# Transformer layer: grouped-query causal attention followed by a gated feed-forward block

A Trainium2 kernel in raw Bass, and a series of changes to it. Each change is traced through the code, then its result is given.

The kernel runs one transformer layer in raw engine programs for the sync, GPSIMD, scalar, vector and tensor queues, ordered by explicit semaphores. Matmul operands, apart from the warm-up and the transposes, are split into a high and a low part, and `product` sums three matmuls per term. Attention walks steps (j, i) of head and query tile: a first head, a loop over `GROUPS - 1` groups of four heads, and the last three heads; `extras` says which projection, V transpose or "pv" unit the tensor engine adds at each step. These units alternate between ACC banks 0 and 2, and `Tally` turns their running counts into semaphore thresholds, adding `PER` times the group number inside the loop. The feed-forward part then reuses some of the same buffers.

## The inputs

The reference program's inputs, by name, type and shape:

~~~text
L0_attn_x: float32 [1, 1024, 512]
L0_attn_wq: float32 [512, 4096]
L0_attn_wk: float32 [512, 1024]
L0_attn_wv: float32 [512, 1024]
L0_attn_wo: float32 [4096, 512]
L0_ffn_ln_w: float32 [512]
L0_ffn_gate_w: float32 [1792, 512]
L0_ffn_up_w: float32 [1792, 512]
L0_ffn_down_w: float32 [512, 1792]
~~~

## The kernel

This version passes the check below. Parts that the changes do not touch are left out, as marked.

~~~python
from contextlib import ExitStack
import concourse.bass as bass
from concourse import mybir
F32 = mybir.dt.float32
F32R = mybir.dt.float32r
BF16 = mybir.dt.bfloat16
ALU = mybir.AluOpType
ACT = mybir.ActivationFunctionType
AX = mybir.AxisListType
P = 128
HEADS, KV_HEADS, HD = 32, 8, 128
T, HID, INTER = 1024, 512, 1792
REP = HEADS // KV_HEADS
NT = T // P
NC = HID // P
HALF = T // 2
HT = NT // 2
GROUPS = KV_HEADS
PAIRS = INTER // (2 * P)
LN_EPS = 1e-5
RMS_EPS = 1e-5
SCALAR_TILES = NT - 1
EARLY_TILES = 2
WARM_UP = 9
MASKED = 3.0e38
QB = P // 4
PITCH = (4, 7)
UNITS = (16, 29)
SENT = ((0, 1), (2, 3), (4, 5), (6,), (7,))
ADDS_BEFORE = 2
KV_AT = {(2, 2): ("k", 0), (3, 2): ("k", 1), (3, 6): ("v", 0), (4, 2): ("v", 1)}
class Tally:
    PER = {
        "tile": REP * NT,
        "head": REP, "pt0": REP * 2, "pt1": REP * 3,
        "x": REP * 4 + 6,
        "copy": REP * 2 + 4,
        "split": REP * 2 + 2,
        "y": REP * NT,
        "rope": REP * 2 + 2,
# ... lines 41 to 47 left out
    def __init__(self):
        self.n = dict.fromkeys(self.PER, 0)
        self.marks = {}
        self.group = 0
    def __getitem__(self, kind):
        return self.n[kind] + self.PER[kind] * self.group
    def at(self, kind, local):
        return local + self.PER[kind] * self.group
    def mark(self, name, kind):
        self.marks[name] = (kind, self.n[kind])
    def marked(self, name):
        return self.at(*self.marks[name])
    def add(self, kind, count=1):
        self.n[kind] += count
    def enter(self, group):
        self.group = group
    def leave(self, iterations):
        self.group = 0
        for kind, per in self.PER.items():
            self.n[kind] += per * (iterations - 1)
        for name, (kind, local) in self.marks.items():
            self.marks[name] = (kind, local + self.PER[kind] * (iterations - 1))
def products(kind, half):
    return {"pv": HT * (half + 1), "vt": HT}.get(kind, NC)
def extras(j, i, last=False):
    heads = REP if last else 2 * REP
    if i == 0 and j + 1 < heads:
        return [("q", 0, j + 1, 0, NC)]
    if i == 5 and j + 1 < heads:
        return [("q", 1, j + 1, 0, NC)]
    if (j, i) in KV_AT and not last:
        return [KV_AT[j, i] + (REP, 0, NC)]
    if i == 3 and j > 0:
        return [("pv", 1, j - 1, 0, HT)]
    if i == 4:
        return [("pv", 1, j - 1, HT, NT)] * (j > 0) + [("vt", h, j, 0, HT) for h in range(2)] * (j % REP == 0)
    if i == 7:
        return [("pv", 0, j, 0, HT)]
    return []
def row_tiles(j, i):
    return {1: [0, 1, 2], 2: [3], 6: [4, 5], 7: [6, 7]}.get(i, []) if j > 0 else []
def finished(j, i, last=False):
    return [(kind, half, head) for kind, half, head, _, end in extras(j, i, last) if end == products(kind, half)]
HIGH_AT = ((3, 0), (5, 0), (7, 0), (0, 1), (1, 1))
LOW_AT = {0: (2, 3), 1: (4,)}
ROPE_STEPS = {"sum": 2, "high": 3, "low": 4}
def ropes_due(stage, j, i, last=False):
    def projected(ago):
        jj, ii = divmod(j * NT + i - ago, NT)
        return [unit for unit in (finished(jj, ii, last) if jj >= 0 else []) if unit[0] in "qk"]
    before = sum(len(projected(later)) for later in range(1, ROPE_STEPS[stage]))
    return [unit + (before, before + len(projected(0))) for unit in projected(ROPE_STEPS[stage])]
FIRST_HEAD = [(0, i) for i in range(NT)]
LOOP_STEPS = [(j, i) for j in range(1, REP + 1) for i in range(NT)]
LAST_STEPS = [(j, i) for j in range(1, REP) for i in range(NT)]
X_PARTS = [(0, 0, 1), (0, 1, 2), (0, 2, NC), (1, 0, 2), (1, 2, NC)]
START = [("q", 0), ("k", 0), ("q", 1), ("k", 1), ("v", 0), ("v", 1)]
def score_chunks(i):
    width = P * (i + 1)
    if width <= 512:
        return [(0, 0, width)]
    return [(0, 0, width // 2), (512, width // 2, width // 2)]
def layer_kernel(nc, x, x_t, wq, wk, wv, wo, ln_w, gate_t, up_t, down_t, cos_t, sin_t, out):
    x_v = x.rearrange("b (i p) d -> p (b i) d", p=P)
# ... lines 112 to 120 left out
    with ExitStack() as ctx:
        def sb(name, shape, dt=F32):
            return ctx.enter_context(nc.sbuf_tensor(name, [P] + shape, dt))
        def sem(name):
            return ctx.enter_context(nc.semaphore(name))
# ... lines 126 to 152 left out
        def flat(tensor):
            dims = "abc"[:len(tensor.shape) - 1]
            return tensor[:] if len(dims) == 1 else tensor[:].rearrange(f"p {' '.join(dims)} -> p ({' '.join(dims)})")
        def part(tensor, at, shape):
            size = shape[0] * shape[1]
            return flat(tensor)[:, at:at + size].rearrange("p (a b) -> p a b", b=shape[1])
# ... lines 159 to 167 left out
        S = ctx.enter_context(nc.psum_tensor("S", [P, 2, T], F32))
        ACC = ctx.enter_context(nc.psum_tensor("ACC", [P, 4, HALF], F32))
        xbank = [[S[:, c // 2, (c % 2) * HALF:(c % 2 + 1) * HALF] for c in range(NC)],
                 [ACC[:, c] for c in range(NC)]]
        def of_tiles(tensor, tiles, key=None):
            half, first, count = tiles[0] // HT, tiles[0] % HT, len(tiles)
            units = tensor[half][:].rearrange("p a (n i) -> p a n i", i=QB)
            if key is not None:
                at = first * PITCH[half] + key
                return units[:, :, at:at + (count - 1) * PITCH[half] + 1:PITCH[half], :]
            rows, at = tiles[-1] + 1, first * PITCH[half]
            if count == 1:
                return units[:, :, at:at + rows, :].rearrange("p a r i -> p a (r i)")
            whole = units[:, :, at:at + count * PITCH[half], :].rearrange("p a (u r) i -> p a u (r i)", u=count)
            return whole[:, :, :, 0:rows * QB]
        def by_query(tensor, half):
            return tensor[:, half * HALF:(half + 1) * HALF].rearrange("p (u a i) -> p a u i", u=HT, a=4)
        def by_block(bank):
            return ACC[:, bank].rearrange("p (a u i) -> p a u i", a=4, u=HT)
# ... lines 187 to 235 left out
        def _(sp):
# ... lines 237 to 246 left out
            def load_wq(h):
                sp.wait_ge(wq_done, h)
                sp.dma_start(wq_raw[:], wq_v[:, :, bass.ds(h * HD, HD)]).then_inc(wq_in, 16)
            def load_wo(h, before, count):
                sp.wait_ge(before, count)
                wo_rows = wo[bass.ds(h * HD, HD), :].rearrange("p (c n) -> p c n", c=NC)
                sp.dma_start(wkvo_raw[:], wo_rows).then_inc(wo_in, 16)
# ... lines 254 to 261 left out
            def turn_over(k):
                half, tiles = SENT[k][0] // HT, SENT[k]
                cols = slice(tiles[0] % HT * PITCH[half] * QB, (tiles[-1] % HT * PITCH[half] + tiles[-1] + 1) * QB)
                for a in range(4):
                    src = turned[half][a * QB:(a + 1) * QB, :, cols]
                    sp.dma_start(PT_lo[half][:, a, cols].bitcast(F32), src).then_inc(pt_in[k], 16)
            def step(j, i, last=False):
                n.add("tile")
                for k, tiles in enumerate(SENT):
                    if tiles[-1] == i:
                        sp.wait_ge(turn_done, n["tile"])
                        turn_over(k)
                for kind, half, _ in finished(j, i, last):
                    n.add("x")
                    if kind in "qk":
                        rotate()
                    n.add("copy", kind == "v")
# ... lines 279 to 282 left out
                n.add("copy", kind == "v")
                if u == 0:
                    load_wq(1)
            load_wq(2)
            sp.wait_ge(xt_lo_done, 2 * NC)
            sp.dma_start(y[:], x_v).then_inc(x_in, 16)
            for j, i in FIRST_HEAD:
                if i == 5:
                    load_wo(0, wkv_done, 2)
                step(j, i)
                if i == 1:
                    with nc.allow_non_contiguous_dma(reason="512 words, once"):
                        sp.dma_start(ln_w_sb[:], ln_w_v).then_inc(ln_w_in, 16)
            with sp.Fori(0, GROUPS - 1) as g:
                n.enter(g)
                for j, i in LOOP_STEPS:
                    if i == 1 and j in (1, 3):
                        sp.wait_ge(wo_done, g * REP + j)
                        w_v = wk_v if j == 1 else wv_v
                        sp.dma_start(wkvo_raw[:], w_v[:, :, bass.ds(g * HD + HD, HD)]).then_inc(wkv_in, 16)
                    if i == 0:
                        load_wq(g * REP + (j + 2))
# ... lines 305 to 308 left out
            for j, i in LAST_STEPS:
# ... lines 310 to 314 left out
                if (j, i) == (REP - 1, 5):
                    sp.wait_ge(pt_in[0], HEADS * 64)
                    sp.wait_ge(pt_in[1], HEADS * 64)
                    sp.dma_start(gate_raw, gate_v[:, :, 0:2 * P]).then_inc(gate_in, 16)
                    sp.wait_ge(rope_sum_done, n["rope"])
                    sp.dma_start(up_raw, up_v[:, :, 0:2 * P]).then_inc(up_in, 16)
            def load_gate_up(p):
# ... lines 322 to 325 left out
            def load_down(p):
                sp.dma_start(down_raw, down_v[:, bass.ds(p * 2, 2), :]).then_inc(down_in, 16)
            sp.wait_ge(turn_done, HEADS * NT)
            load_down(0)
            load_gate_up(1)
# ... lines 331 to 341 left out
        def _(pool):
# ... lines 343 to 353 left out
            def split(kind, raw, hi, lo, arrived, done, both=False):
                if both:
                    pool.wait_ge(arrived, n[kind] * 16 + 16)
                    nc.gpsimd.tensor_tensor(hi, raw, zero[:, 0:1].to_broadcast([P, NC * HD]), ALU.add).then_inc(w_hi_done, 1)
                pool.wait_ge(w_hi_done, n["wq"] + n["wo"] + n["wkv"] + 1)
                nc.gpsimd.tensor_tensor(lo, raw, hi.bitcast(F32), ALU.subtract).then_inc(done, 1)
                n.add(kind)
            def split_wq(both=False):
                split("wq", flat(wq_raw), flat(wq_hi), flat(wq_lo), wq_in, wq_done, both)
            def split_wkv(first=False, both=False):
                hi, lo = (wo_hi[:, 1], wo_lo[:, 1]) if first else (flat(wkv_hi), flat(wkv_lo))
                split("wkv", flat(wkvo_raw), hi, lo, wkv_in, wkv_done, both)
            def split_wo():
                slot = n.n["wo"] % 2
                split("wo", flat(wkvo_raw), wo_hi[:, slot], wo_lo[:, slot], wo_in, wo_done)
            def rope_sum(half, ago):
                r, cols = (n.n["rope"] - 1 - ago) % 2, slice(half * HALF, (half + 1) * HALF)
                n.add(f"rot{r}")
                pool.wait_ge(rot_in[r], n[f"rot{r}"] * 32)
                nc.gpsimd.tensor_tensor(qk_raw[:, r], qk_raw[:, r], cos_sb[:, cols], ALU.mult).then_inc(product_done, 1)
                nc.gpsimd.tensor_tensor(rope_s[:, r], rope_s[:, r], sin_sb[:, cols], ALU.mult).then_inc(product_done, 1)
                n.add("product", 2)
                pool.wait_ge(product_done, n["product"])
                nc.gpsimd.tensor_tensor(qk_raw[:, r], qk_raw[:, r], rope_s[:, r], ALU.add).then_inc(rope_sum_done, 1)
            def rope_low(hi, lo, ago=0):
                r = (n.n["rope"] - 1 - ago) % 2
                pool.wait_ge(rope_hi_done, n["rope"] - ago)
                nc.gpsimd.tensor_tensor(lo, qk_raw[:, r], hi.bitcast(F32), ALU.subtract).then_inc(rope_lo_done, 1)
            def k_half(a, slot, half):
                return a[:, bass.ds(slot, 1), half * HALF:(half + 1) * HALF].rearrange("p a b -> p (a b)")
            def qk_halves(kind, half, head, k_slot):
                if kind == "q":
                    return [a[:, half * HALF:(half + 1) * HALF] for a in (Q_hi, Q_lo)]
                return [k_half(a, k_slot, half) for a in (K_hi, K_lo)]
            def pt_low(k):
                pool.wait_ge(pt_hi_done[0], n["pt0"] + 1)
                lo, hi = of_tiles(PT_lo, SENT[k]), of_tiles(PT_hi, SENT[k])
                nc.gpsimd.tensor_tensor(lo, lo.bitcast(F32), hi.bitcast(F32), ALU.subtract).then_inc(pt_lo_done[0], 1)
                n.add("pt0")
            def step(j, i, k_slot, last=False):
                if i == 4 and not last and j in (1, 3):
                    split_wkv()
                for _, half, _, later, _ in ropes_due("sum", j, i, last):
                    rope_sum(half, later)
                for kind, half, head, later, _ in ropes_due("low", j, i, last):
                    rope_low(*qk_halves(kind, half, head, k_slot), later)
                if i == 4:
                    pt_low(0)
                if i == 7:
                    split_wo()
                if i == 6:
                    if not (last and j >= REP - 2):
                        split_wq()
                    pt_low(1)
                for kind, half, head in finished(j, i, last):
                    n.add("rope", kind in "qk")
                    n.add("copy", kind in "qkv")
            pool.wait_ge(wq_done, 1)
            n.add("wq")
            split_wkv(both=True)
            split_wkv(first=True, both=True)
            pool.wait_ge(x_done, 3)
            split_wq(both=True)
            pool.wait_ge(cos_in, 16)
            pool.wait_ge(sin_in, 16)
            pool.wait_ge(rope_lo_done, 4)
            n.add("copy", len(START))
            n.add("rope", 4)
# ... lines 422 to 439 left out
            def weight_low(number, raw, w):
                pool.wait_ge(fw_hi_done, number + 1)
                nc.gpsimd.tensor_tensor(w[1], raw, w[0].bitcast(F32), ALU.subtract).then_inc(fw_lo_done, 1)
            def pair(p, last=False):
                for u in range(4):
                    act_low(u, p * 4 + (u + 1))
# ... lines 446 to 456 left out
        def _(act_e):
            n = Tally()
            def exponent(j, i):
                slot, at = n.n["tile"] % 2, n.n["tile"] % 4
                act_e.wait_ge(max_done, n["tile"] + 1)
                if n.n["tile"] >= 2:
                    act_e.wait_ge(turn_done, n["tile"] - 1)
                width = P * (i + 1)
                src, dst = S[:, slot, 0:width], probs[:, slot, 0:width]
                if width > 512:
                    src = S[:, slot].rearrange("p (a b) -> p a b", a=2)[:, :, 0:width // 2]
                    dst = dst.rearrange("p (a b) -> p a b", a=2)
                nc.scalar.activation(dst, src, ACT.Exp, bias=neg_max[:, at:at + 1], scale=-1.0,
                                     accum_out=row_sum[:, j % 2, i:i + 1]).then_inc(exp_done, 1)
                n.add("tile")
            def pt_high(k, head):
                act_e.wait_ge(pt_in[k], head * 64 + 64)
                nc.scalar.activation(of_tiles(PT_hi, SENT[k]), of_tiles(PT_lo, SENT[k]).bitcast(F32),
                                     ACT.Copy).then_inc(pt_hi_done[SENT[k][0] // HT], 1)
            def weight_hi(kind, hi, raw, arrived):
                act_e.wait_ge(arrived, n[kind] * 16 + 16)
                nc.scalar.activation(hi, raw, ACT.Copy).then_inc(w_hi_done, 1)
                n.add(kind)
            def rope_high(hi, ago=0, summed=qk_raw):
                act_e.wait_ge(rope_sum_done, n["rope"] - ago)
                nc.scalar.activation(hi, summed[:, (n.n["rope"] - 1 - ago) % 2], ACT.Copy).then_inc(rope_hi_done, 1)
            def copy_out(kind, half, start=False):
                act_e.wait_ge(x_done, n["x"] + 1)
                dst, src = qk_raw[:, n.n["rope"] % 2], ACC[:, n.n["x"] % 2 * 2]
                if kind == "v":
                    dst = V_stage[:, half * HALF:(half + 1) * HALF].rearrange("p (k i b) -> p k b i", k=HT, b=4)
                    src = src.rearrange("p (k b i) -> p k b i", k=HT, b=4)
                if kind in "qk" and n.n["rope"] >= 2:
                    act_e.wait_ge(rope_sum_done if start else rope_lo_done, n["rope"] - 1)
                nc.scalar.activation(dst, src, ACT.Copy,
                                     scale=-1.0 if kind == "q" else 1.0).then_inc(copy_done, 1)
                n.add("rope", kind in "qk")
                n.add("x")
            def split_high(kind, half):
                act_e.wait_ge(x_done, n["x"] + 1)
                bank = n.n["x"] % 2 * 2
                if kind == "pv":
                    dst, src = by_query(O_hi, half), by_block(bank)
                else:
                    dst, src = V_hi[:, half * HT:(half + 1) * HT, :].rearrange("p a b -> p (a b)"), ACC[:, bank]
                nc.scalar.activation(dst, src, ACT.Copy).then_inc(split_hi_done, 1)
                n.add("x")
            def step(j, i, k_slot, last=False):
                if not (last and (j, i) == LAST_STEPS[-1]):
                    exponent(j + (i + 1) // NT, (i + 1) % NT)
                for kind, half, head in finished(j, i, last):
                    if kind in "qkv":
                        copy_out(kind, half)
                    else:
                        split_high(kind, half)
                for k, (step_of, ago) in enumerate(HIGH_AT):
                    if i == step_of and j >= ago:
                        pt_high(k, n["head"] - ago)
                if i == 3 and not last and j in (1, 3):
                    weight_hi("wkv", flat(wkv_hi), flat(wkvo_raw), wkv_in)
                if i == 7:
                    weight_hi("wo", wo_hi[:, n.n["wo"] % 2], flat(wkvo_raw), wo_in)
                if i == 5 and not (last and j >= REP - 2):
                    weight_hi("wq", flat(wq_hi), flat(wq_raw), wq_in)
                n.add("head", i == NT - 1)
                for kind, half, head, _, later in ropes_due("high", j, i, last):
                    cols = slice(half * HALF, (half + 1) * HALF)
                    hi = Q_hi[:, cols] if kind == "q" else \
                        K_hi[:, bass.ds(k_slot, 1), cols].rearrange("p a b -> p (a b)")
                    rope_high(hi, later)
            def xT_high(half, count, banks, scale=False):
                for c in range(NC):
                    act_e.wait_ge(xt_done, count + c + 1)
                    nc.scalar.activation(xT_hi[:, c, half * HALF:(half + 1) * HALF], banks[c], ACT.Copy,
                                         scale=ln_w_sb[:, c:c + 1] if scale else 1.0).then_inc(xt_hi_done, 1)
            act_e.wait_ge(wq_in, 16)
            nc.scalar.activation(wq_hi[:], wq_raw[:], ACT.Copy).then_inc(w_hi_done, 1)
            for arrived, (half, begin, end) in zip(x_t_in, X_PARTS):
                act_e.wait_ge(arrived, 16)
                for c in range(begin, end):
                    cols = slice(half * HALF, (half + 1) * HALF)
                    nc.scalar.activation(xT_hi[:, c, cols], xT_raw[:, c, cols], ACT.Copy).then_inc(xt_hi_done, 1)
            def start_high(u, ago):
                kind, half = START[u]
                cols = slice(half * HALF, (half + 1) * HALF)
                rope_high(Q_hi[:, cols] if kind == "q" else K_hi[:, 0, cols], ago, start_c)
# ... lines 543 to 560 left out
            def deviation(cols, squares, eps, scale):
                nc.scalar.activation(spread[:, cols], squares, ACT.Sqrt, bias=eps[:], scale=scale).then_inc(std_done, 1)
            def layer_deviation(half):
                act_e.wait_ge(var_done, (half + 1) * HT)
                cols = slice(half * HT, (half + 1) * HT)
                deviation(cols, mean_var[:, cols, 1], eps_ln, 1.0)
            def rms_deviation(half):
                for t in range(half * HT, (half + 1) * HT):
                    act_e.wait_ge(ln_done, t + 1)
                    if t >= 2:
                        act_e.wait_ge(sq_done, t - 1)
                    nc.scalar.activation(V_stage[:, t % 2 * HID:(t % 2 + 1) * HID], y[:, t, :], ACT.Square,
                                         accum_out=sum_sq[:, t:t + 1]).then_inc(sq_done, 1)
                act_e.wait_ge(sq_done, (half + 1) * HT)
                cols = slice(half * HT, (half + 1) * HT)
                deviation(cols, sum_sq[:, cols], eps_rms, 1.0 / HID)
            def weight_high(p, which):
                raw, w = ((gate_raw, gT), (up_raw, uT), (down_raw, dT))[which]
                act_e.wait_ge((gate_in, up_in, down_in)[which], p * 16 + 16)
                nc.scalar.activation(w[0], raw, ACT.Copy).then_inc(fw_hi_done, 1)
            def silu(p, u):
                act_e.wait_ge(gu_done, p * 4 + (u + 1))
                nc.scalar.activation(qk_raw[:, u % 2], S[:, u % 2, 0:HALF], ACT.Silu).then_inc(silu_done, 1)
            def act_high(p, u):
                half, i2 = divmod(u, 2)
                act_e.wait_ge(prod_done, p * 4 + (u + 1))
                cols = slice(half * HALF, (half + 1) * HALF)
                nc.scalar.activation(act[0][:, i2, cols], rope_s[:, u % 2], ACT.Copy).then_inc(act_hi_done, 1)
            def pair(p, first=False, last=False):
                for u in range(4):
                    silu(p, u)
# ... lines 592 to 595 left out
                        if not first:
                            act_e.wait_ge(y_done, p * NT + y_base)
                        weight_high(p, 2)
                if not last:
                    weight_high(p + 1, 0)
                    weight_high(p + 1, 1)
            y_base = HEADS * NT
            act_e.wait_ge(eps_done, 1)
            nc.scalar.activation(table_scratch[:], eps_ln[:], ACT.Sqrt)
            pt_high(3, HEADS - 1)
            pt_high(4, HEADS - 1)
            layer_deviation(0)
            split_high("pv", 1)
            rms_deviation(0)
            weight_high(0, 0)
            weight_high(0, 1)
            act_e.wait_ge(ln_w_in, 16)
            xT_high(0, 0, xbank[0], scale=True)
            layer_deviation(1)
            rms_deviation(1)
# ... lines 616 to 619 left out
            def normalise(t):
                act_e.wait_ge(shift_done, t + 1)
                nc.scalar.activation(y[:, t, :], y[:, t, :], ACT.Identity, bias=shift[:, t:t + 1],
                                     scale=inv_spread[:, t:t + 1]).then_inc(out_ready, 1)
# ... lines 624 to 629 left out
        def _(dve):
            n = Tally()
            def maximum(i):
                slot, at = n.n["tile"] % 2, n.n["tile"] % 4
                dve.wait_ge(score_done, n["tile"] + 1)
                dve.sem_inc(scores_seen, 1)
                width = P * (i + 1)
                src = S[:, slot, 0:width]
                if width > 512:
                    src = S[:, slot].rearrange("p (a b) -> p a b", a=2)[:, :, 0:width // 2]
                bias = mask[:, T - width:T]
                if width > 512:
                    bias = bias.rearrange("p (a b) -> p a b", a=2)
                nc.vector.tensor_tensor_reduce(src, src, bias, scale=1.0, scalar=MASKED, op0=ALU.add, op1=ALU.min,
                                               accum_out=neg_max[:, at:at + 1]).then_inc(max_done, 1)
                n.add("tile")
            def turn(i, tile):
                dve.wait_ge(exp_done, n.at("tile", tile + 1))
                half, u = divmod(i, HT)
                dst = turned[half][:, :, u * PITCH[half] * QB:(u * PITCH[half] + i + 1) * QB]
                src = probs[:, tile % 2, 0:(i + 1) * P]
                nc.vector.transpose(dst.rearrange("p b (r i) -> p r b i", i=QB),
                                    src.rearrange("p (r b i) -> p r b i", b=4, i=QB)).then_inc(turn_done, 1)
            def pt_low(k):
                dve.wait_ge(pt_hi_done[1], n["pt1"] + 1)
                lo, hi = of_tiles(PT_lo, SENT[k]), of_tiles(PT_hi, SENT[k])
                nc.vector.tensor_tensor(lo, lo.bitcast(F32), hi.bitcast(F32), ALU.subtract).then_inc(pt_lo_done[1], 1)
                n.add("pt1")
# ... lines 658 to 663 left out
            def start_rope(k, meanwhile=None):
# ... lines 665 to 667 left out
                if k >= 2:
                    dve.wait_ge(rope_lo_done, k - 1)
                nc.vector.tensor_tensor(start_c[:, r], qk_raw[:, r], cos_sb[:, cols], ALU.mult).then_inc(start_product_done, 1)
                if k >= 1:
# ... lines 672 to 677 left out
                nc.vector.tensor_tensor(start_c[:, r], start_c[:, r], rope_s[:, r], ALU.add).then_inc(rope_sum_done, 1)
            def split_low(kind, half, head):
                dve.wait_ge(split_hi_done, n["split"] + 1)
                bank = n.n["x"] % 2 * 2
                if kind == "pv":
                    (hi, lo), src = [by_query(a, half) for a in (O_hi, O_lo)], by_block(bank)
                else:
                    hi, lo = [a[:, half * HT:(half + 1) * HT, :].rearrange("p a b -> p (a b)") for a in (V_hi, V_lo)]
                    src = ACC[:, bank]
                nc.vector.tensor_tensor(lo, src, hi.bitcast(F32), ALU.subtract).then_inc(split_done, 1)
                n.add("x")
                n.add("split")
                if kind == "pv":
                    reciprocals(head, half)
            def reciprocals(head, half):
                rows = slice(half * HT, (half + 1) * HT)
                nc.vector.reciprocal(row_rcp[:, head % 2, rows], row_sum[:, head % 2, rows]).then_inc(rcp_done, 1)
                n.add("recip")
            def add_rows(t, head):
                dve.wait_ge(y_done, n["y"] + 1)
                dve.wait_ge(rcp_done, n["recip"])
                nc.vector.scalar_tensor_tensor(out=y[:, t, :], in0=ACC[:, 1 + n.n["y"] % 2 * 2],
                                               scalar=row_rcp[:, head % 2, t:t + 1], in1=y[:, t, :],
                                               op0=ALU.mult, op1=ALU.add).then_inc(y_free, 1)
                n.add("y")
            def step(j, i, last=False):
                tile = n.n["tile"] - 1
                if not (last and (j, i) == LAST_STEPS[-1]):
                    maximum((i + 1) % NT)
                turn(i, tile)
                for k in LOW_AT.get(i, ()) if j > 0 else ():
                    pt_low(k)
                for kind, half, head in finished(j, i, last):
                    if kind in ("pv", "vt"):
                        split_low(kind, half, head)
                    else:
                        n.add("x")
                for t in row_tiles(j, i):
                    add_rows(t, j - 1)
            nc.vector.memset(eps_ln[:], LN_EPS).then_inc(eps_done, 1)
            dve.wait_ge(w_hi_done, 1)
            nc.vector.tensor_tensor(wq_lo[:], wq_raw[:], wq_hi[:].bitcast(F32), ALU.subtract).then_inc(wq_done, 1)
            for half in range(2):
                for c in range(NC):
                    dve.wait_ge(xt_hi_done, half * NC + c + 1)
                    cols = slice(half * HALF, (half + 1) * HALF)
                    nc.vector.tensor_tensor(xT_lo[:, c, cols], xT_raw[:, c, cols], xT_hi[:, c, cols].bitcast(F32),
                                            ALU.subtract).then_inc(xt_lo_done, 1)
# ... lines 726 to 731 left out
            start_low(3)
            dve.wait_ge(copy_done, len(START))
            nc.vector.memset(eps_rms[:], RMS_EPS).then_inc(y_free, ADDS_BEFORE)
            n.add("x", len(START))
# ... lines 736 to 743 left out
            for j, i in LAST_STEPS:
                step(j, i, last=True)
            def product(p, u, first=False):
                dve.wait_ge(silu_done, p * 4 + (u + 1))
                if u >= 2 or not first:
# ... lines 749 to 751 left out
            def down_add(p, t):
                dve.wait_ge(y_done, p * NT + (y_base + t + 1))
                nc.vector.tensor_tensor(y[:, t, :], ACC[:, t % HT], y[:, t, :], ALU.add).then_inc(y_free, 1)
# ... lines 755 to 759 left out
            def statistics(t, rows_done):
                dve.wait_ge(y_free, rows_done + ADDS_BEFORE)
                nc.vector.bn_stats(stats[:, t, :], y[:, t, :]).then_inc(stats_done, 1)
# ... lines 763 to 775 left out
            def layer_norm(t):
                return nc.vector.tensor_scalar(y[:, t, :], y[:, t, :], mean_var[:, t, 0:1], inv_spread[:, t:t + 1],
                                               ALU.subtract, ALU.mult)
            def rms_norm(t):
                nc.vector.tensor_scalar(nx[t], y[:, t, :], inv_spread[:, t:t + 1], None, ALU.mult).then_inc(nx_done, 1)
            def xT_low(half):
                for c in range(NC):
                    dve.wait_ge(xt_hi_done, (2 + half) * NC + c + 1)
                    cols = slice(half * HALF, (half + 1) * HALF)
                    nc.vector.scalar_tensor_tensor(out=xT_lo[:, c, cols], in0=xbank[half][c], scalar=ln_w_sb[:, c:c + 1],
                                                   in1=xT_hi[:, c, cols].bitcast(F32), op0=ALU.mult,
                                                   op1=ALU.subtract).then_inc(xt_lo_done, 1)
            tiles = [range(HT), range(HT, NT)]
            cols = [slice(0, HT), slice(HT, NT)]
            dve.wait_ge(ln_w_in, 16)
            for t in tiles[0]:
                add_rows(t, REP - 1)
            variances(tiles[0], n["y"])
            for k in (2, 3, 4):
                pt_low(k)
            inverses(1, cols[0])
            for t in tiles[0]:
                if t == 2:
                    split_low("pv", 1, REP - 1)
# ... lines 800 to 824 left out
            def inverse(t):
                dve.wait_ge(std_done, 5 + t)
                nc.vector.reciprocal(inv_spread[:, t:t + 1], spread[:, t:t + 1]).then_inc(inv_done, 1)
# ... lines 828 to 855 left out
        def _(pe):
            n = Tally()
            def product(dst, a, b, start, stop):
                nc.tensor.matmul(dst, a[0], b[0], start=start, stop=False)
                nc.tensor.matmul(dst, a[0], b[1], start=False, stop=False)
                return nc.tensor.matmul(dst, a[1], b[0], start=False, stop=stop)
            def scores(j, i, k_slot):
                slot = n.n["tile"] % 2
                if i % HT == 0:
                    pe.wait_ge(rope_lo_done, n.marked(("q", i // HT)))
                if n.n["tile"] >= 2:
                    pe.wait_ge(exp_done, n["tile"] - 1)
                q = [a[:, i * P:(i + 1) * P] for a in (Q_hi, Q_lo)]
                for col, key, width in score_chunks(i):
                    dst = S[:, slot, col:col + width]
                    k = [a[:, bass.ds(k_slot, 1), key:key + width].rearrange("p a b -> p (a b)") for a in (K_hi, K_lo)]
                    nc.tensor.matmul(dst, q[0], k[0], start=True, stop=False)
                    nc.tensor.matmul(dst, q[0], k[1], start=False, stop=False)
                    last = nc.tensor.matmul(dst, q[1], k[0], start=False, stop=True)
                last.then_inc(score_done, 1)
                n.add("tile")
            def other(kind, half, head, begin, end, start=False):
                bank = n.n["x"] % 2 * 2
                acc, count = ACC[:, bank], products(kind, half)
                if begin == 0 and ("bank", bank) in n.marks:
                    pe.wait_ge(copy_done if n.marks["bank", bank][0] == "copy" else split_done, n.marked(("bank", bank)))
                if begin == 0 and kind in "qkv":
                    if kind == "q":
                        pe.wait_ge(wq_done, n["wq"] + 1)
                    else:
                        pe.wait_ge(wkv_done, n["wkv"] + 1)
                for k in range(begin, end):
                    if start and kind == "q":
                        pe.wait_ge(xt_lo_done, half * NC + k + 1)
                    if kind in "qkv":
                        w = (wq_hi, wq_lo) if kind == "q" else (wkv_hi, wkv_lo)
                        if start and kind == "v":
                            w = [a[:, 1].rearrange("p (c n) -> p c n", n=HD) for a in (wo_hi, wo_lo)]
                        cols = slice(half * HALF, (half + 1) * HALF)
                        last = product(acc, [a[:, k, :] for a in w], [a[:, k, cols] for a in (xT_hi, xT_lo)],
                                       k == 0, k == count - 1)
                    if kind == "vt":
                        key = (half * HT + k) * P
                        last = nc.tensor.transpose(acc[:, k * P:(k + 1) * P], V_stage[:, key:key + P], ident[:])
                    if kind == "pv":
                        first = max(0, k - HT * half)
                        if k == 0:
                            pe.wait_ge(pt_lo_done[half], (n[f"pv{half}"] + 1) * (2 + half))
                        pts = [of_tiles(pt, range(half * HT + first, half * HT + HT), k) for pt in (PT_hi, PT_lo)]
                        last = product(acc.rearrange("p (a u i) -> p a u i", a=4, i=QB)[:, :, first:, :],
                                       [v[:, k, :] for v in (V_hi, V_lo)], pts, k == 0, k == count - 1)
                if end < count:
                    return
                last.then_inc(x_done, 1)
                n.add("x")
                released = "copy" if kind in "qkv" else "split"
                n.add(released)
                n.mark(("bank", bank), released)
                if kind == "pv":
                    n.mark((kind, half), released)
                    n.add(f"pv{half}")
                if kind in "qk":
                    n.add("rope")
                    n.mark((kind, half), "rope")
                if half == 1 and kind in "qkv":
                    n.add("wq" if kind == "q" else "wkv")
            def rows(t):
                if t % HT == 0:
                    pe.wait_ge(split_done, n.marked(("pv", t // HT)))
                pe.wait_ge(wo_done, n["wo"] + 1)
                pe.wait_ge(y_free, n["y"] + (ADDS_BEFORE - 1))
                cols, slot = slice(t * P, (t + 1) * P), n.n["wo"] % 2
                o, w = (O_hi[:, cols], O_lo[:, cols]), (wo_hi[:, slot], wo_lo[:, slot])
                product(ACC[:, 1 + n.n["y"] % 2 * 2], o, w, True, True).then_inc(y_done, 1)
                n.add("y")
                n.add("wo", t == NT - 1)
            def step(j, i, slots, last=False):
                if not (last and (j, i) == LAST_STEPS[-1]):
                    following = j + (i + 1) // NT
                    scores(following, (i + 1) % NT, slots[following // REP])
                for part in extras(j, i, last):
                    other(*part)
                for t in row_tiles(j, i):
                    rows(t)
            def transpose_rows(half):
                for t in range(half * HT, (half + 1) * HT):
                    pe.wait_ge(nx_done, t + 1)
                    for c in range(NC):
                        last = nc.tensor.transpose(xbank[half][c][:, t % HT * P:(t % HT + 1) * P],
                                                   nx[t][:, c * P:(c + 1) * P], ident[:])
                        if t % HT == HT - 1:
                            last.then_inc(xt_done, 1)
            pe.wait_ge(const_done, 5)
            for _ in range(WARM_UP):
                nc.tensor.matmul(ACC[:, 1, 0:P], ident[:], ident[:], start=True, stop=True).then_inc(warm_done, 1)
            pe.wait_ge(warm_done, WARM_UP)
            for u, (kind, half) in enumerate(START):
                other(kind, half, 0, 0, NC, start=True)
                if kind == "k":
                    n.mark(("q", half), "rope")
            scores(0, 0, 0)
            for j, i in FIRST_HEAD:
                step(j, i, (0, 0))
            with pe.Fori(0, GROUPS - 1) as g:
                n.enter(g)
                slots = (pe.snap(g % 2), pe.snap((g + 1) % 2))
                for j, i in LOOP_STEPS:
                    step(j, i, slots)
            n.leave(GROUPS - 1)
            for j, i in LAST_STEPS:
                step(j, i, ((GROUPS - 1) % 2, 0), last=True)
            def gate_up(p, u, first=False):
                half, i2 = divmod(u, 2)
                if u >= 2 or not first:
                    pe.wait_ge(prod_done, p * 4 + (u - 1))
                cols, rows = slice(half * HALF, (half + 1) * HALF), slice(i2 * P, (i2 + 1) * P)
                for bank, w in enumerate((gT, uT)):
                    if u == 0:
                        pe.wait_ge(fw_lo_done, p * 3 + (1 + bank))
                    for c in range(NC):
                        if first and (u, bank, c) == (1, 1, NC // 2):
                            pe.wait_ge(y_free, y_base + ADDS_BEFORE)
                            transpose_rows(1)
                        if first and u % 2 == 0 and bank == 0:
                            pe.wait_ge(xt_lo_done, (2 + half) * NC + c + 1)
                        last = product(S[:, u % 2, bank * HALF:(bank + 1) * HALF], [a[:, c, rows] for a in w],
                                       [a[:, c, cols] for a in (xT_hi, xT_lo)], c == 0, c == NC - 1)
                last.then_inc(gu_done, 1)
            def down(p, t):
                if t % HT == 0:
                    pe.wait_ge(act_lo_done, p * 4 + (2 + t // HT * 2))
                pe.wait_ge(y_free, p * NT + (y_base + t + (ADDS_BEFORE - HT + 1)))
                cols = slice(t * P, (t + 1) * P)
                for i2 in range(2):
# ... lines 990 to 992 left out
            def pair(p):
                for u in range(4):
                    gate_up(p, u)
                downs(p)
            def downs(p, tiles=range(NT)):
                if 0 in tiles:
                    pe.wait_ge(fw_lo_done, p * 3 + 3)
                for t in tiles:
                    down(p, t)
            for t in range(HT):
                rows(t)
            other("pv", 1, REP - 1, 0, NT)
            for t in range(HT, NT):
                rows(t)
            y_base = n["y"]
            transpose_rows(0)
            gate_up(0, 0, first=True)
            gate_up(0, 1, first=True)
            gate_up(0, 2, first=True)
# ... lines 1012 to 1035 left out
_INS = ['L0_attn_x', 'L0_attn_wq', 'L0_attn_wk', 'L0_attn_wv', 'L0_attn_wo',
        'L0_ffn_ln_w', 'L0_ffn_gate_w', 'L0_ffn_up_w', 'L0_ffn_down_w']
def kernel(**inputs):
# ... lines 1039 to 1052 left out
    for name, a in arrays.items():
        args.append(nc.dram_tensor(name, a.shape, mybir.dt.from_np(a.dtype), kind="ExternalInput").ap())
    args.append(nc.dram_tensor("out_0_dram", (1, T, HID), F32, kind="ExternalOutput").ap())
# ... lines 1056 to 1059 left out
~~~

## The check

Each version is built for the chip and then run in the instruction-level simulator with its race detector on. The run must end, and the outputs must be finite and agree with the reference within bounds. A version can fail by a data race (a PSUM bank conflict among them), a semaphore race, a deadlock, NaN or inf, wrong values, a read of memory that it has not written, or a refusal by the build. The simulator fills memory that was never written with NaN and refuses most reads of bytes that still belong to an earlier tile.

## Change 1, to the kernel above

~~~diff
--- before.py
+++ after.py
@@ -73,8 +73,10 @@
     heads = REP if last else 2 * REP
     if i == 0 and j + 1 < heads:
         return [("q", 0, j + 1, 0, NC)]
-    if i == 5 and j + 1 < heads:
-        return [("q", 1, j + 1, 0, NC)]
+    if i == 5:
+        return [("q", 1, j + 1, 0, NC)] * (j + 1 < heads) + [("vt", 0, j, 0, HT)] * (j % REP == 0)
+    if i == 6 and j % REP == 0:
+        return [("vt", 1, j, 0, HT)]
     if (j, i) in KV_AT and not last:
         return [KV_AT[j, i] + (REP, 0, NC)]
     if i == 3 and j > 0:
~~~

The two V transposes ("vt") get new places: half 0 now also follows the second "q" unit at step 5, and half 1 is also issued at step 6. Two things are to be checked: whether each "vt" unit reads V_stage only after both "v" copies are complete, and whether the bank waits in other() still place the writes of V_hi and V_lo before the "pv" products that read them.

Units count from zero: START takes 0 to 5, and "v" half 1 is unit 5, bank 2, the sixth copy. The diff leaves `+ [("vt", h, j, 0, HT) for h in range(2)] * (j % REP == 0)` under `if i == 4:`, so the "vt" units run at step 4 and again at steps 5 and 6. The first one, unit 7 in bank 2, waits for copy 6, so both "v" copies precede it. In the first head "pv" is unit 12, bank 0, and waits for the split of unit 10, a "vt" half 0; V_hi and V_lo are in time.

The counts decide. One trip issues 8 "q", 4 "k" and "v", 8 "pv" and 4 "vt": 24 units against `"x": REP * 4 + 6,` which is 22. Thirteen units precede the loop, so x_done reaches 37 after trip 0. The first "q" unit of trip 1 is the 38th, yet `act_e.wait_ge(x_done, n["x"] + 1)` asks 13 + 22 + 1 = 36. copy_out reads ACC bank 2 unordered against the matmuls writing it, a bank collision by the Trainium skill's page "PSUM — Partial Sum Buffer".

Verdict: it fails with a data race.

Result: the version failed with a data race.

~~~text
PsumBankConflict: PSUM bank conflict (core 0): Activation READ(ACC) and the earlier PE WRITE(ACC) both use PSUM bank 6, partitions 0-31, and nothing orders them: the earlier instruction is PE instruction #731 and engine Activation is only synchronized with PE instructions through #719. Two engines may not access one 2048-byte PSUM bank within the same 32-partition quadrant at the same time, reads included and whether or not their bytes overlap (here partitions 0-127 on PE and 0-127 on Activation): the bank is one single-ported RAM per partition and the hardware does not arbitrate. On trn2 the NEFF runs to completion and NRT reports TRAINIUM_NC_ERROR_TYPE_PSUM_COLLISION (NRT_EXEC_COMPLETED_WITH_ERR, code 1004), a colliding read can return corrupted data and a colliding Activation or DVE write is mostly dropped; measured for every pairing of a PE write, an Activation read or write and a DVE read or write in one block, clean across quadrants and across banks. Order the two with a semaphore wait, or put them on different banks. (neuron-cc's scheduler fences such pairs, in a pass concourse does not run; Tile serializes the accesses to each PSUM bank.)
[cut]
~~~

## Change 2, to the kernel above

~~~diff
--- before.py
+++ after.py
@@ -73,23 +73,25 @@
     heads = REP if last else 2 * REP
     if i == 0 and j + 1 < heads:
         return [("q", 0, j + 1, 0, NC)]
-    if i == 5 and j + 1 < heads:
-        return [("q", 1, j + 1, 0, NC)]
+    if i == 5:
+        return [("q", 1, j + 1, 0, NC)] * (j + 1 < heads) + [("vt", 0, j, 0, HT)] * (j % REP == 0)
+    if i == 6 and j % REP == 0:
+        return [("vt", 1, j, 0, HT)]
     if (j, i) in KV_AT and not last:
         return [KV_AT[j, i] + (REP, 0, NC)]
     if i == 3 and j > 0:
         return [("pv", 1, j - 1, 0, HT)]
     if i == 4:
-        return [("pv", 1, j - 1, HT, NT)] * (j > 0) + [("vt", h, j, 0, HT) for h in range(2)] * (j % REP == 0)
+        return [("pv", 1, j - 1, HT, NT)] * (j > 0)
     if i == 7:
         return [("pv", 0, j, 0, HT)]
     return []
 def row_tiles(j, i):
-    return {1: [0, 1, 2], 2: [3], 6: [4, 5], 7: [6, 7]}.get(i, []) if j > 0 else []
+    return {1: [0, 1], 2: [2, 3], 6: [4, 5], 7: [6, 7]}.get(i, []) if j > 0 else []
 def finished(j, i, last=False):
     return [(kind, half, head) for kind, half, head, _, end in extras(j, i, last) if end == products(kind, half)]
 HIGH_AT = ((3, 0), (5, 0), (7, 0), (0, 1), (1, 1))
-LOW_AT = {0: (2, 3), 1: (4,)}
+LOW_AT = {0: (2,), 1: (3,), 2: (4,)}
 ROPE_STEPS = {"sum": 2, "high": 3, "low": 4}
 def ropes_due(stage, j, i, last=False):
     def projected(ago):
@@ -391,20 +393,18 @@
                 nc.gpsimd.tensor_tensor(lo, lo.bitcast(F32), hi.bitcast(F32), ALU.subtract).then_inc(pt_lo_done[0], 1)
                 n.add("pt0")
             def step(j, i, k_slot, last=False):
+                if i == 7:
+                    split_wo()
+                if i in (4, 5):
+                    pt_low(i - 4)
                 if i == 4 and not last and j in (1, 3):
                     split_wkv()
                 for _, half, _, later, _ in ropes_due("sum", j, i, last):
                     rope_sum(half, later)
                 for kind, half, head, later, _ in ropes_due("low", j, i, last):
                     rope_low(*qk_halves(kind, half, head, k_slot), later)
-                if i == 4:
-                    pt_low(0)
-                if i == 7:
-                    split_wo()
-                if i == 6:
-                    if not (last and j >= REP - 2):
-                        split_wq()
-                    pt_low(1)
+                if i == 6 and not (last and j >= REP - 2):
+                    split_wq()
                 for kind, half, head in finished(j, i, last):
                     n.add("rope", kind in "qk")
                     n.add("copy", kind in "qkv")
@@ -504,18 +504,18 @@
             def step(j, i, k_slot, last=False):
                 if not (last and (j, i) == LAST_STEPS[-1]):
                     exponent(j + (i + 1) // NT, (i + 1) % NT)
+                if i == 7:
+                    weight_hi("wo", wo_hi[:, n.n["wo"] % 2], flat(wkvo_raw), wo_in)
+                for k, (step_of, ago) in enumerate(HIGH_AT):
+                    if i == step_of and j >= ago:
+                        pt_high(k, n["head"] - ago)
                 for kind, half, head in finished(j, i, last):
                     if kind in "qkv":
                         copy_out(kind, half)
                     else:
                         split_high(kind, half)
-                for k, (step_of, ago) in enumerate(HIGH_AT):
-                    if i == step_of and j >= ago:
-                        pt_high(k, n["head"] - ago)
                 if i == 3 and not last and j in (1, 3):
                     weight_hi("wkv", flat(wkv_hi), flat(wkvo_raw), wkv_in)
-                if i == 7:
-                    weight_hi("wo", wo_hi[:, n.n["wo"] % 2], flat(wkvo_raw), wo_in)
                 if i == 5 and not (last and j >= REP - 2):
                     weight_hi("wq", flat(wq_hi), flat(wq_raw), wq_in)
                 n.add("head", i == NT - 1)
@@ -700,18 +700,20 @@
                                                scalar=row_rcp[:, head % 2, t:t + 1], in1=y[:, t, :],
                                                op0=ALU.mult, op1=ALU.add).then_inc(y_free, 1)
                 n.add("y")
+            def splits(j, i, last=False):
+                for kind, half, head in finished(j, i, last) if j >= 0 else ():
+                    if kind in ("pv", "vt"):
+                        split_low(kind, half, head)
+                    else:
+                        n.add("x")
             def step(j, i, last=False):
                 tile = n.n["tile"] - 1
                 if not (last and (j, i) == LAST_STEPS[-1]):
                     maximum((i + 1) % NT)
                 turn(i, tile)
+                splits(*((j, i - 1) if i else (j - 1, NT - 1)), last)
                 for k in LOW_AT.get(i, ()) if j > 0 else ():
                     pt_low(k)
-                for kind, half, head in finished(j, i, last):
-                    if kind in ("pv", "vt"):
-                        split_low(kind, half, head)
-                    else:
-                        n.add("x")
                 for t in row_tiles(j, i):
                     add_rows(t, j - 1)
             nc.vector.memset(eps_ln[:], LN_EPS).then_inc(eps_done, 1)
@@ -787,6 +789,7 @@
                                                    op1=ALU.subtract).then_inc(xt_lo_done, 1)
             tiles = [range(HT), range(HT, NT)]
             cols = [slice(0, HT), slice(HT, NT)]
+            splits(*LAST_STEPS[-1], last=True)
             dve.wait_ge(ln_w_in, 16)
             for t in tiles[0]:
                 add_rows(t, REP - 1)
@@ -899,6 +902,8 @@
                         last = nc.tensor.transpose(acc[:, k * P:(k + 1) * P], V_stage[:, key:key + P], ident[:])
                     if kind == "pv":
                         first = max(0, k - HT * half)
+                        if k == 0 and head % REP == 0:
+                            pe.wait_ge(split_done, n.marked(("vt", half)))
                         if k == 0:
                             pe.wait_ge(pt_lo_done[half], (n[f"pv{half}"] + 1) * (2 + half))
                         pts = [of_tiles(pt, range(half * HT + first, half * HT + HT), k) for pt in (PT_hi, PT_lo)]
@@ -911,8 +916,9 @@
                 released = "copy" if kind in "qkv" else "split"
                 n.add(released)
                 n.mark(("bank", bank), released)
+                if released == "split":
+                    n.mark((kind, half), released)
                 if kind == "pv":
-                    n.mark((kind, half), released)
                     n.add(f"pv{half}")
                 if kind in "qk":
                     n.add("rope")
~~~

The V transposes move to steps 5 and 6 with their own wait before "pv", the vector engine's splits run one step later, and row tiles, pt_low, pt_high and weight splits are reordered. Two things are to be checked: whether turn_over writes PT_lo[1] only after the previous head's "pv" half 1 has read it, and whether splits handles every unit exactly once across the loop and last-step boundaries.

turn_over(2) writes PT_lo[1] at step 5, behind `sp.wait_ge(turn_done, n["tile"])`, so after turn of tile 5; pieces 3 and 4 follow at steps 6 and 7. In its step (j, 5) the vector engine calls maximum(6) before turn, and maximum waits on score_done of tile 6. The tensor engine issues those scores at (j, 5), after both parts of ("pv", 1, j - 1) at steps 3 and 4. The Trainium skill's page "TensorE: Matmul & The Clock Gate" states that MATMULs complete in program order, so the old PT_lo[1] has been read.

splits at (j, i) takes the units finished one step earlier. At (0, 0) the test `if j >= 0` gives none. At (1, 0) it names (0, 7): the first head's "pv" half 0 on trip 0, and on later trips that of (4, 7), whose head has the same `head % 2`. A trip covers 22 units and 10 splits, equal to PER. LAST_STEPS opens with the final (4, 7), and `splits(*LAST_STEPS[-1], last=True)` takes (3, 7). Every unit is handled once.

Verdict: it passes the check.

Result: the version passed the check.

## Change 3, on top of change 2

~~~diff
--- before.py
+++ after.py
@@ -74,9 +74,7 @@
     if i == 0 and j + 1 < heads:
         return [("q", 0, j + 1, 0, NC)]
     if i == 5:
-        return [("q", 1, j + 1, 0, NC)] * (j + 1 < heads) + [("vt", 0, j, 0, HT)] * (j % REP == 0)
-    if i == 6 and j % REP == 0:
-        return [("vt", 1, j, 0, HT)]
+        return [("q", 1, j + 1, 0, NC)] * (j + 1 < heads) + [("vt", h, j, 0, HT) for h in range(2)] * (j % REP == 0)
     if (j, i) in KV_AT and not last:
         return [KV_AT[j, i] + (REP, 0, NC)]
     if i == 3 and j > 0:
@@ -902,8 +900,6 @@
                         last = nc.tensor.transpose(acc[:, k * P:(k + 1) * P], V_stage[:, key:key + P], ident[:])
                     if kind == "pv":
                         first = max(0, k - HT * half)
-                        if k == 0 and head % REP == 0:
-                            pe.wait_ge(split_done, n.marked(("vt", half)))
                         if k == 0:
                             pe.wait_ge(pt_lo_done[half], (n[f"pv{half}"] + 1) * (2 + half))
                         pts = [of_tiles(pt, range(half * HT + first, half * HT + HT), k) for pt in (PT_hi, PT_lo)]
@@ -916,9 +912,8 @@
                 released = "copy" if kind in "qkv" else "split"
                 n.add(released)
                 n.mark(("bank", bank), released)
-                if released == "split":
+                if kind == "pv":
                     n.mark((kind, half), released)
-                if kind == "pv":
                     n.add(f"pv{half}")
                 if kind in "qk":
                     n.add("rope")
~~~

Both V transposes are issued at step 5 after the second "q" unit, and the explicit split_done wait and mark for "vt" are removed. Two things are to be checked: whether the bank waits alone order the V_hi and V_lo writes before each "pv" half reads them, and whether the waits of the three units at step 5 can all be met without a cycle among the engines.

In the first head the units are "q" 6 and 7, "vt" 8 and 9, "pv" half 0 10; the bank is the unit number modulo 2, times 2. Unit 10, bank 0, waits for the split of unit 8, which follows the write of V_hi half 0 and itself writes V_lo half 0, all that its four key tiles read. "pv" half 1 is unit 12, bank 0, and waits for split_done of 3; "vt", "vt" and unit 10 are the only splits due by then, so both halves are written. A trip adds 22 units, an even number, so the banks repeat.

At (4, 5), "q" half 1 (29) waits for the copy of "v" half 1 (27) from step 2 and for a wq_done count that half 0 met at step 0. "vt" half 0 (30) waits for the split of "pv" half 1 (28); the vector engine does it at (4, 5) after maximum(6), whose scores are issued before these units. "vt" half 1 (31) waits for the copy of 29, which the scalar engine runs before either "vt" split_high. No wait needs a later unit.

Verdict: it passes the check.

Result: the version passed the check.

## Change 4, to the kernel above

~~~diff
--- before.py
+++ after.py
@@ -391,20 +391,18 @@
                 nc.gpsimd.tensor_tensor(lo, lo.bitcast(F32), hi.bitcast(F32), ALU.subtract).then_inc(pt_lo_done[0], 1)
                 n.add("pt0")
             def step(j, i, k_slot, last=False):
+                if i == 7:
+                    split_wo()
+                if i in (4, 5):
+                    pt_low(i - 4)
                 if i == 4 and not last and j in (1, 3):
                     split_wkv()
                 for _, half, _, later, _ in ropes_due("sum", j, i, last):
                     rope_sum(half, later)
                 for kind, half, head, later, _ in ropes_due("low", j, i, last):
                     rope_low(*qk_halves(kind, half, head, k_slot), later)
-                if i == 4:
-                    pt_low(0)
-                if i == 7:
-                    split_wo()
-                if i == 6:
-                    if not (last and j >= REP - 2):
-                        split_wq()
-                    pt_low(1)
+                if i == 6 and not (last and j >= REP - 2):
+                    split_wq()
                 for kind, half, head in finished(j, i, last):
                     n.add("rope", kind in "qk")
                     n.add("copy", kind in "qkv")
~~~

On the GPSIMD engine, step now calls split_wo and both pt_low pieces before the rope work, and pt_low(1) runs at step 5 instead of step 6. Two things are to be checked: whether every wait on pt_hi_done[0] and w_hi_done at the new positions is met without needing later GPSIMD work, and whether split_wkv, split_wq and split_wo keep the order in which w_hi_done is counted.

pt_low(0) at step 4 waits for pt_hi_done[0] of 2j + 1, raised by pt_high(0) at the scalar engine's step 3. pt_low(1) at step 5 waits for 2j + 2, raised by pt_high(1) at step 5, behind copy_out of "q" half 1. That copy_out waits for rope_lo_done of every rope but the newest. For j of 2 and 3 in the loop the newest is "k" from step 2, and "q" half 0 from step 0 gets its rope_low at GPSIMD step 4; otherwise the newest is "q" half 0 itself. split_wo at step 7 waits for weight_hi("wo"), behind split_high of "pv" half 0, which needs pt_lo_done[0] from GPSIMD steps 4 and 5. The scores of the next head's tile 0 need the rope_low of step 4. None of these needs rope work now placed behind the calls.

The scalar engine raises w_hi_done for "wkv" at step 3, "wq" at 5 and "wo" at 7. GPSIMD calls split_wkv at 4, split_wq at 6 and split_wo at 7, under the same conditions. So `n["wq"] + n["wo"] + n["wkv"] + 1` still names the matching increment.

Verdict: it passes the check.

Result: the version passed the check.

## Change 5, on top of change 3

~~~diff
--- before.py
+++ after.py
@@ -73,8 +73,8 @@
     heads = REP if last else 2 * REP
     if i == 0 and j + 1 < heads:
         return [("q", 0, j + 1, 0, NC)]
-    if i == 5:
-        return [("q", 1, j + 1, 0, NC)] * (j + 1 < heads) + [("vt", h, j, 0, HT) for h in range(2)] * (j % REP == 0)
+    if i == 5 and j + 1 < heads:
+        return [("q", 1, j + 1, 0, NC)]
     if (j, i) in KV_AT and not last:
         return [KV_AT[j, i] + (REP, 0, NC)]
     if i == 3 and j > 0:
~~~

The entry in extras at step 5 now returns only the second "q" unit, without the two "vt" units that followed it. Two things are to be checked: whether V_hi and V_lo are written before the "pv" products read them, and whether the units issued per loop iteration still equal the "x" and "split" counts in Tally.PER.

In the version it starts from, the step 5 entry is the only one in extras that yields "vt". V_hi is written in the branch of split_high that is not "pv", and V_lo in that of split_low; in the steps both calls take their kinds from finished, which now offers only "pv" among them, and "pv" goes to O_hi and O_lo. The reader is `[v[:, k, :] for v in (V_hi, V_lo)]` in other. It first runs at (0, 7) as unit 8, bank 0, after "q" units 6 and 7. Its waits are the copy of unit 6 and pt_lo_done[0] of 2, and both are met with no V tile written.

The counts are a second fault. A trip now issues 8 "q", 2 "k", 2 "v" and 8 "pv", 20 units and 8 splits, against 22 and 10 in PER. In trip 1 the first copy_out asks x_done for 9 + 22 + 1 = 32, while its unit is the 30th.

Step (0, 7) lies before the loop, so the first matmul of that "pv" unit is met first: it takes V_hi[:, 0, :], which nothing has written.

Verdict: it reads memory that it has not written, or goes out of bounds.

Result: the version read memory that it had not written, or went out of bounds.

~~~text
RuntimeError: Attempt to read data for sbuf tensor V_hi (id: 19) accessed memory that's uninitialized
~~~

## Change 6, on top of change 2

~~~diff
--- before.py
+++ after.py
@@ -28,7 +28,7 @@
 UNITS = (16, 29)
 SENT = ((0, 1), (2, 3), (4, 5), (6,), (7,))
 ADDS_BEFORE = 2
-KV_AT = {(2, 2): ("k", 0), (3, 2): ("k", 1), (3, 6): ("v", 0), (4, 2): ("v", 1)}
+KV_AT = {(1, 6): ("k", 0), (2, 6): ("k", 1), (3, 6): ("v", 0), (4, 6): ("v", 1)}
 class Tally:
     PER = {
         "tile": REP * NT,
@@ -71,37 +71,44 @@
     return {"pv": HT * (half + 1), "vt": HT}.get(kind, NC)
 def extras(j, i, last=False):
     heads = REP if last else 2 * REP
-    if i == 0 and j + 1 < heads:
-        return [("q", 0, j + 1, 0, NC)]
-    if i == 5:
-        return [("q", 1, j + 1, 0, NC)] * (j + 1 < heads) + [("vt", 0, j, 0, HT)] * (j % REP == 0)
-    if i == 6 and j % REP == 0:
-        return [("vt", 1, j, 0, HT)]
+    units = []
+    if i in (0, 2) and j + 1 < heads:
+        units += [("q", i // 2, j + 1, 0, NC)]
+    if i == 3 and j > 0:
+        units += [("pv", 1, j - 1, 0, HT)]
+    if i == 4 and j > 0:
+        units += [("pv", 1, j - 1, HT, NT)]
+    if i == 7:
+        units += [("pv", 0, j, 0, HT)]
     if (j, i) in KV_AT and not last:
-        return [KV_AT[j, i] + (REP, 0, NC)]
-    if i == 3 and j > 0:
-        return [("pv", 1, j - 1, 0, HT)]
-    if i == 4:
-        return [("pv", 1, j - 1, HT, NT)] * (j > 0)
-    if i == 7:
-        return [("pv", 0, j, 0, HT)]
-    return []
+        units += [KV_AT[j, i] + (REP, 0, NC)]
+    if (j % REP, i) in ((0, 6), (1, 1)):
+        units += [("vt", j % REP, j, 0, HT)]
+    return units
 def row_tiles(j, i):
-    return {1: [0, 1], 2: [2, 3], 6: [4, 5], 7: [6, 7]}.get(i, []) if j > 0 else []
+    ago, tiles = ROWS_AT.get(i, (1, []))
+    return [(t, j - ago) for t in tiles if j >= ago]
 def finished(j, i, last=False):
     return [(kind, half, head) for kind, half, head, _, end in extras(j, i, last) if end == products(kind, half)]
 HIGH_AT = ((3, 0), (5, 0), (7, 0), (0, 1), (1, 1))
 LOW_AT = {0: (2,), 1: (3,), 2: (4,)}
-ROPE_STEPS = {"sum": 2, "high": 3, "low": 4}
+ROWS_AT = {0: (2, [6, 7]), 1: (1, [0, 1]), 4: (1, [2]), 5: (1, [3]), 7: (1, [4, 5])}
+LATER = {("q", 0): (2, 3, 4), ("q", 1): (3, 5, 6), ("k", 0): (2, 3, 4), ("k", 1): (2, 3, 4)}
+STAGES = ("sum", "high", "low")
 def ropes_due(stage, j, i, last=False):
     def projected(ago):
         jj, ii = divmod(j * NT + i - ago, NT)
         return [unit for unit in (finished(jj, ii, last) if jj >= 0 else []) if unit[0] in "qk"]
-    before = sum(len(projected(later)) for later in range(1, ROPE_STEPS[stage]))
-    return [unit + (before, before + len(projected(0))) for unit in projected(ROPE_STEPS[stage])]
-FIRST_HEAD = [(0, i) for i in range(NT)]
-LOOP_STEPS = [(j, i) for j in range(1, REP + 1) for i in range(NT)]
-LAST_STEPS = [(j, i) for j in range(1, REP) for i in range(NT)]
+    due = []
+    for ago in range(NT, 0, -1):
+        before = sum(len(projected(later)) for later in range(1, ago))
+        due += [unit + (before, before + len(projected(0))) for unit in projected(ago)
+                if LATER[unit[:2]][STAGES.index(stage)] == ago]
+    return due
+ALL_STEPS = [(j, i) for j in range(REP + 2) for i in range(NT)]
+FIRST_HEAD = ALL_STEPS[:NT + 1]
+LOOP_STEPS = ALL_STEPS[NT + 1:(REP + 1) * NT + 1]
+LAST_STEPS = ALL_STEPS[NT + 1:REP * NT]
 X_PARTS = [(0, 0, 1), (0, 1, 2), (0, 2, NC), (1, 0, 2), (1, 2, NC)]
 START = [("q", 0), ("k", 0), ("q", 1), ("k", 1), ("v", 0), ("v", 1)]
 def score_chunks(i):
@@ -291,6 +298,8 @@
             for j, i in FIRST_HEAD:
                 if i == 5:
                     load_wo(0, wkv_done, 2)
+                if (j, i) == (1, 0):
+                    load_wq(3)
                 step(j, i)
                 if i == 1:
                     with nc.allow_non_contiguous_dma(reason="512 words, once"):
@@ -516,7 +525,7 @@
                         split_high(kind, half)
                 if i == 3 and not last and j in (1, 3):
                     weight_hi("wkv", flat(wkv_hi), flat(wkvo_raw), wkv_in)
-                if i == 5 and not (last and j >= REP - 2):
+                if i == 3 and not (last and j >= REP - 2):
                     weight_hi("wq", flat(wq_hi), flat(wq_raw), wq_in)
                 n.add("head", i == NT - 1)
                 for kind, half, head, _, later in ropes_due("high", j, i, last):
@@ -602,8 +611,8 @@
             y_base = HEADS * NT
             act_e.wait_ge(eps_done, 1)
             nc.scalar.activation(table_scratch[:], eps_ln[:], ACT.Sqrt)
-            pt_high(3, HEADS - 1)
-            pt_high(4, HEADS - 1)
+            for k in (3, 4):
+                pt_high(k, HEADS - 1)
             layer_deviation(0)
             split_high("pv", 1)
             rms_deviation(0)
@@ -714,8 +723,8 @@
                 splits(*((j, i - 1) if i else (j - 1, NT - 1)), last)
                 for k in LOW_AT.get(i, ()) if j > 0 else ():
                     pt_low(k)
-                for t in row_tiles(j, i):
-                    add_rows(t, j - 1)
+                for t, head in row_tiles(j, i):
+                    add_rows(t, head)
             nc.vector.memset(eps_ln[:], LN_EPS).then_inc(eps_done, 1)
             dve.wait_ge(w_hi_done, 1)
             nc.vector.tensor_tensor(wq_lo[:], wq_raw[:], wq_hi[:].bitcast(F32), ALU.subtract).then_inc(wq_done, 1)
@@ -789,6 +798,8 @@
                                                    op1=ALU.subtract).then_inc(xt_lo_done, 1)
             tiles = [range(HT), range(HT, NT)]
             cols = [slice(0, HT), slice(HT, NT)]
+            for t in (6, 7):
+                add_rows(t, REP - 2)
             splits(*LAST_STEPS[-1], last=True)
             dve.wait_ge(ln_w_in, 16)
             for t in tiles[0]:
@@ -865,7 +876,7 @@
             def scores(j, i, k_slot):
                 slot = n.n["tile"] % 2
                 if i % HT == 0:
-                    pe.wait_ge(rope_lo_done, n.marked(("q", i // HT)))
+                    pe.wait_ge(rope_lo_done, n.marked(("q", i // HT, j % 2)))
                 if n.n["tile"] >= 2:
                     pe.wait_ge(exp_done, n["tile"] - 1)
                 q = [a[:, i * P:(i + 1) * P] for a in (Q_hi, Q_lo)]
@@ -922,7 +933,7 @@
                     n.add(f"pv{half}")
                 if kind in "qk":
                     n.add("rope")
-                    n.mark((kind, half), "rope")
+                    n.mark((kind, half, head % 2), "rope")
                 if half == 1 and kind in "qkv":
                     n.add("wq" if kind == "q" else "wkv")
             def rows(t):
@@ -941,7 +952,7 @@
                     scores(following, (i + 1) % NT, slots[following // REP])
                 for part in extras(j, i, last):
                     other(*part)
-                for t in row_tiles(j, i):
+                for t, _ in row_tiles(j, i):
                     rows(t)
             def transpose_rows(half):
                 for t in range(half * HT, (half + 1) * HT):
~~~

The projections, V transposes, row tiles and rope stages are rescheduled, with loop boundaries moved one step later and "q" and "k" marks keyed by head parity. Two things are to be checked: whether the first head's scores wait on rope_lo_done for the K halves as well as Q, and whether rows and add_rows process the same tiles of the same heads after LAST_STEPS.

START projects "q" half 0, "k" half 0, "q" half 1, "k" half 1, so their rope counts are 1, 2, 3, 4. other stores them by `n.mark((kind, half, head % 2), "rope")`, which gives ("q", 0, 0) the value 1 and ("k", 0, 0) the value 2. The START loop still runs `n.mark(("q", half), "rope")` after each "k", under a two-part key. scores reads `n.marked(("q", i // HT, j % 2))`, so that later value never reaches it. scores(0, 0, 0) therefore waits for rope_lo_done of 1, the low part of Q alone; tile 0 has no exp_done wait. Its second matmul reads K_lo, whose half 0 is the second increment of rope_lo_done. Read and write are unordered.

`ROWS_AT` puts tiles 6 and 7 of head j - 2 at (j, 0). LAST_STEPS ends at (3, 7), leaving those of head REP - 2. The vector engine adds them with `add_rows(t, REP - 2)`, while the tensor engine's tail begins `for t in range(HT):` with tile 0. That second fault lies after LAST_STEPS; scores(0, 0, 0) runs before the first step and is met first.

Verdict: it fails with a data race.

Result: the version failed with a data race.

~~~text
RaceCondition: Single-core race (core 0)
READ(K_lo) without proper synchronization with prior op WRITE(K_lo) which is DVE instruction #19, but this READ is only synchronized with DVE instructions through #17.
Prior Instruction I-1930 : DVE TensorTensor wait:S[rope_hi_done]>=2 out=[dt.float32r@K_lo_set:[[2048, 128], [1, 512]]] in=[dt.float32@turned1_set+512:[[3712, 128], [1, 512]], dt.float32@K_hi_set:[[2048, 128], [1, 512]]] op=AluOpType.subtract  update:S[rope_lo_done]++1
Current Instruction I-3091 :  PE Matmult out=[dt.float32@S_set:[[2048, 128], [1, 128]]] in=[dt.float32r@K_lo_set:[[2048, 128], [1, 128]], dt.float32r@Q_hi_set:[[1024, 128], [1, 128]]] start_tensor_calc=False stop_tensor_calc=False tile_size=(128, 128) tile_position=(0, 0) 
~~~
